# A change to a kernel

A Trainium2 kernel in raw Bass for eight cores. Each change is traced through the code before it is run; then its result is given, and at the end why.

## The inputs

From the reference program:

~~~python
kernel_name = 'mk_seq_postln_d1_jaxref_1024_29d540'
~~~

The reference program's inputs, by name, type and shape, before any split over the cores:

~~~text
L0_attn_x: float32 [1, 16384, 1024]
L0_attn_qkv_w: float32 [1024, 3072]
L0_attn_qkv_b: float32 [3072]
L0_attn_rq_w: float32 [1024, 256]
L0_attn_rq_b: float32 [256]
L0_attn_rkv_w: float32 [1024, 512]
L0_attn_rkv_b: float32 [512]
L0_attn_rout_w: float32 [256, 1024]
L0_attn_rout_b: float32 [1024]
L0_attn_out_w: float32 [1024, 1024]
L0_attn_out_b: float32 [1024]
L0_attn_gl_w: float32 [64, 1]
L0_attn_gr_w: float32 [64, 1]
L0_ffn_router_w: float32 [16, 1024]
L0_ffn_correction_bias: float32 [16]
L0_ffn_gate_w: float32 [16, 1024, 256]
L0_ffn_up_w: float32 [16, 1024, 256]
L0_ffn_down_w: float32 [16, 256, 1024]
L0_ffn_shared_gate_w: float32 [2048, 1024]
L0_ffn_shared_up_w: float32 [2048, 1024]
L0_ffn_shared_down_w: float32 [1024, 2048]
~~~

## The kernel

This version passes the check below. Parts that the changes do not touch are left out, as marked.

~~~python
import numpy as np
import concourse.bass as bass
import concourse.mybir as mybir
from concourse.alu_op_type import AluOpType as OP
from concourse.bass_utils import run_bass_kernel_spmd
from contextlib import ExitStack
F32 = mybir.dt.float32
BF16 = mybir.dt.bfloat16
I32 = mybir.dt.int32
U32 = mybir.dt.uint32
AF = mybir.ActivationFunctionType
AXX = mybir.AxisListType.X
# ... lines 13 to 30 left out
SCRATCH = [("local_sp", [128, 8, 2048], BF16), ("y1_sp", [16, 128, 1024], F32),
           ("hs_sp", [16, 128, 16, 128], BF16),
# ... lines 33 to 35 left out
CONSTS_GE = [("rep16", [16, 8, 128]), ("glgr", [128, 16, 16]), ("latmask", [128, 16, 64])]
# ... lines 37 to 41 left out
def declare(nc, ctx):
# ... lines 43 to 55 left out
    k.cc = ExitStack()
    for nm, shp in CONSTS_SP:
        k.t[nm] = k.cc.enter_context(nc.sbuf_tensor(nm, shp, F32))
    for nm, shp in CONSTS_GE:
        k.t[nm] = k.cc.enter_context(nc.sbuf_tensor(nm, shp, BF16))
    for nm, shp, dt in [("rq_sb", [128, 2, 2048], BF16), ("rk_bd", [128, 2, 2, 64], BF16),
                        ("rv_bd", [128, 2, 2, 64], BF16)]:
        k.t[nm] = k.cc.enter_context(nc.sbuf_tensor(nm, shp, dt))
# ... lines 64 to 70 left out
    k.sem = lambda nm: ctx.enter_context(nc.semaphore(nm))
# ... lines 72 to 75 left out
    k.s_gu = [k.sem(f"gu_ld{i}") for i in range(4)]
# ... lines 77 to 83 left out
Y1ST_ALL = 16 * 8
KB = 1024
W0 = 229344 - 192 * KB
# ... lines 87 to 93 stand in the diff
    return (["q"] * 8 + (["kh"] * 8 + ["vh"] * 2 if c == 0 else []) + ["k"] * 8 + ["v"] * 8
            + ["rq"] * 2)
def pr_table():
# ... lines 97 to 108 left out
def phase0(k):
    nc, d, t = k.nc, k.d, k.t
    c0 = ExitStack()
    S = lambda n, s, dt: c0.enter_context(nc.sbuf_tensor(n, s, dt))
    PS = lambda n, s, dt: c0.enter_context(nc.psum_tensor(n, s, dt))
# ... lines 114 to 132 left out
    ps_pool = PS("ps_pool", [128, 512], F32)
    ps_pr = [PS(f"ps_pr{i}", [128, 512], F32) for i in range(2)]
    ps_sc = [PS(f"ps_sc{i}", [128, 512], F32) for i in range(2)]
    ps_bt = [PS(f"ps_bt{i}", [128, 512], BF16) for i in range(2)]
    ps_pv = PS("ps_pv", [128, 512], F32)
# ... lines 138 to 152 left out
    act_to = lambda n: max(a for a, _ in PR[:n + 1])
    dve_to = lambda n: max(v for _, v in PR[:n + 1])
    ITER = 32 + 4
    def units_of(slot, i):
# ... lines 157 to 160 left out
        if slot == 0:
            return list(enumerate(kinds)) if i == 0 else []
        lo, hi = n * i // 32, n * (i + 1) // 32
        return [(j, kinds[j]) for j in range(lo, hi)] if i < 32 else []
    def gpsimd_p0(e):
# ... lines 166 to 176 left out
        for nm_, _ in CONSTS_GE + CONSTS_GE0:
# ... lines 178 to 196 left out
    def sync_p0(e):
        for nm_, _ in CONSTS_SP + CONSTS_SP0:
            e.dma_start(out=t[nm_][:], in_=d[nm_ + "_in"]).then_inc(k.s_cst, 16)
        e.wait_ge(s_qkvw[3], 16)
        for nm_, _ in CONSTS_LATE:
# ... lines 202 to 370 left out
    def scalar_p0(e):
        def take_first(lo, hi):
            for b in range(lo, hi):
# ... lines 374 to 376 left out
                e.copy(out=dst, in_=ps_bt[b % 2][:].rearrange("p (n m) -> p n m", n=4)).then_inc(x0_ev, 1)
# ... lines 378 to 380 left out
        e.activation(out=t["rqb8"][:], in_=t["rqbt"][:], func=AF.Identity,
                     scale=0.125).then_inc(bias_ok, 1)
        def evict(c, j, kind):
# ... lines 384 to 393 left out
            ps = ps_pr[n % 2]
# ... lines 395 to 405 left out
            else:
                r = j - (34 if c == 0 else 24)
                m = e.activation(out=t["rq_sb"][:, r, c * 512:(c + 1) * 512], in_=ps[:], func=AF.Identity,
                                 scale=0.125, bias=t["rqb8"][:, r:r + 1])
# ... lines 410 to 418 left out
        def take_values(c, g):
# ... lines 420 to 424 left out
            e.copy(out=local_sb[:, f, qt * 128:qt * 128 + 128], in_=ps_pv[:, 0:128]).then_inc(pv_ev, 1)
# ... lines 426 to 454 left out
    def vector_p0(e):
# ... lines 456 to 459 left out
        e.memset(t["rv_bd"][:], 0.0).then_inc(bd_zero, 1)
        e.wait_ge(k.s_cst, CST_ALL)
        e.wait_ge(s_late, 48)
        def evict(c, j, kind):
# ... lines 464 to 467 left out
            ps = ps_pr[n % 2]
# ... lines 469 to 473 left out
            elif kind == "k":
# ... lines 475 to 477 left out
                m = e.tensor_scalar(out=k_bd[c % 2][64:128, r, 1, 128:640], in0=ps[64:128, :],
                                    scalar1=t["qkvbt"][64:128, 8 + r:9 + r], scalar2=None, op0=OP.add,
                                    op1=OP.bypass)
            else:
                r = j - (16 if kind == "vh" else 26 if c == 0 else 16)
                mt, nh = (-1, r) if kind == "vh" else divmod(r, 2)
                if kind == "v" and r == 0 and c >= 2:
                    e.wait_ge(pv_mm, 32 * (c - 1))
                m = e.tensor_tensor(out=v_sb[c % 2][:, 1 + mt, nh * 512:(nh + 1) * 512], in0=ps[:],
                                    in1=t["vbrep"][:, nh * 512:(nh + 1) * 512], op=OP.add)
# ... lines 488 to 503 left out
        def norms(c, g):
# ... lines 505 to 508 left out
            if c == 0 and g < 8:
                e.tensor_scalar(out=rvv[:, G % 4, :], in0=rvv[:, G % 4, :], scalar1=t["rowflag"][:, 0:1],
                                scalar2=None, op0=OP.mult, op1=OP.bypass)
# ... lines 512 to 514 left out
            for hh in range(2):
                v = e.tensor_scalar(out=pn_b[:, G % 3, hh * 256:(hh + 1) * 256],
                                    in0=p_b[:, G % 2, hh * 256:(hh + 1) * 256],
                                    scalar1=rvv[:, G % 4, hh:hh + 1], scalar2=None, op0=OP.mult,
# ... lines 519 to 526 left out
        for slot in range(5):
# ... lines 528 to 530 left out
            for i in range(ITER if slot else 1):
# ... lines 532 to 543 left out
                if slot == 4 and i == 8:
                    n = pr_base(4) + 3
                    for hh in range(2):
                        o = 64 * hh
                        e.wait_ge(pr_mm, n + hh + 1)
                        m = e.tensor_tensor(
                            out=t["rv_bd"][o:o + 64, :, hh, :],
                            in0=ps_pr[(n + hh) % 2][o:o + 64, 0:256].rearrange("p (f h x) -> p f h x", f=2,
                                                                               h=2)[:, :, hh, :],
                            in1=t["rvb"][o:o + 64, :].rearrange("p (f h x) -> p f h x", f=2,
                                                                h=2)[:, :, hh, :], op=OP.add)
# ... lines 555 to 570 left out
GEN_CHUNK = 21
def phase1(k):
    nc, d, t = k.nc, k.d, k.t
    AT = lambda n, s, dt, off: nc.alloc_sbuf_tensor_at(n, s, dt, offset=off)
    k.gu = AT("gu", [128, 16, 2, 8, 128], BF16, GU_OFF)
    k.y1fm = AT("y1fm", [128, 8, 2048], BF16, Y1FM_OFF)
    k.ps_lg = k.ctx.enter_context(nc.psum_tensor("ps_lg", [128, 512], F32))
    c1 = ExitStack()
    S = lambda n, s, dt: c1.enter_context(nc.sbuf_tensor(n, s, dt))
    PS = lambda n, s, dt: c1.enter_context(nc.psum_tensor(n, s, dt))
    outw = AT("outw", [128, 8, 1024], BF16, W0)
    localre = AT("localre", [128, 2, 8, 512], BF16, W0 + 16 * KB)
    remote = AT("remote", [128, 8, 512], BF16, W0 + 32 * KB)
    mixed = [AT("mixed0", [128, 8, 512], BF16, W0 + 40 * KB), AT("mixed1", [128, 8, 512], BF16, GU_OFF + 56 * KB)]
    xres = AT("xres", [128, 2, 1024], F32, HST_OFF)
    y0b = AT("y0b", [128, 2, 1024], F32, HST_OFF + 8 * KB)
    C = W0 + 48 * KB
    y1f = AT("y1f", [128, 2, 1024], F32, C)
    outbrep = AT("outbrep", [128, 1024], F32, C + 8 * KB)
    routw = AT("routw", [128, 2, 1024], BF16, C + 12 * KB)
    lsc = AT("lsc", [128, 2, 8, 64], F32, C + 16 * KB)
    pm_sb = AT("pm_sb", [128, 2, 512], F32, C + 20 * KB)
    lpn = AT("lpn", [128, 2, 8, 64], BF16, C + 24 * KB)
    lpT = AT("lpT", [128, 2, 512], BF16, C + 26 * KB)
    d_bf = AT("d_bf", [128, 2, 512], BF16, C + 28 * KB)
    y1bf = S("y1bf", [128, 2, 1024], BF16)
    latout = S("latout", [128, 2, 512], BF16)
    lmax = S("lmax", [128, 2, 8], F32)
    lsum = S("lsum", [128, 2, 8], F32)
    tf_sb = S("tf_sb", [16, 512], BF16)
    bnst = S("bnst1", [128, 2, 12], F32)
# ... lines 602 to 609 stand in the diff
    s_xres = [k.sem(f"xres{i}") for i in range(2)]
    gen_act, gen_dve = k.sem("gen_act"), k.sem("gen_dve")
    sc_mm, lex, lnm = k.sem("lsc_mm"), k.sem("lex"), k.sem("lnm")
# ... lines 613 to 618 stand in the diff
    g_sc = lambda c, p: GEN_CHUNK * c + p
    g_pv = lambda c, f: GEN_CHUNK * c + 2 + f
    g_ro = lambda c, o: GEN_CHUNK * c + 4 + o
    g_gz = lambda c: GEN_CHUNK * c + 12
# ... lines 623 to 633 left out
    def gpsimd_p1(e):
        e.dma_start(out=routw[:], in_=R3(d["rout_w"])).then_inc(k.s_routw, 16)
        e.dma_start(out=outw[:], in_=R3(d["out_w"])).then_inc(k.s_outw, 16)
        for i, (j0, j1) in enumerate(GU_GROUPS[:3]):
            e.dma_start(out=k.gu[:, j0:j1].rearrange("p j a b x -> p j (a b x)"),
                        in_=d["gu_in"][:, j0:j1]).then_inc(k.s_gu[i], 16)
        e.wait_ge(s_outb, 16)
        for T in range(16):
            e.wait_ge(s_xres[T % 2], 16 * (T // 2 + 1))
            e.tensor_tensor(out=xres[:, T % 2, :], in0=xres[:, T % 2, :], in1=outbrep[:], op=OP.add
                            ).then_inc(xo, 1)
            half = slice(3072 * (T % 2), 3072 * (T % 2) + 3072)
# ... lines 646 to 648 left out
            if T >= 8:
                part = slice(2048 * (T - 8), 2048 * (T - 8) + 2048)
# ... lines 651 to 653 left out
    def sync_p1(e):
        def load_local(c):
            if c >= 2:
                e.wait_ge(mix, 8 * (c - 1))
            e.dma_start(out=localre[:, c % 2], in_=d["local_sp"][:, :, c * 512:(c + 1) * 512]
# ... lines 659 to 667 left out
        for T in range(16):
# ... lines 669 to 672 left out
                load_x(T + 2)
            e.wait_ge(y1f_ok, T + 1)
            e.dma_start(out=d["y1_sp"][T], in_=y1f[:, T % 2, :]).then_inc(k.s_y1st[T % 2], 16)
# ... lines 676 to 698 stand in the diff
                gq = 4 * c + 2 * p + q
                for fh in range(2):
                    m = e.matmul(o[:, 256 * q + 128 * fh:256 * q + 128 * fh + 128],
                                 t["rq_sb"][:, fh, gq * 128:(gq + 1) * 128],
                                 t["rk_bd"][:, fh].rearrange("p a b -> p (a b)"), start=False,
                                 stop=(q == 1 and fh == 1))
            m.then_inc(sc_mm, 1)
        def lat_turns(c):
            m_ = tr_lat(c)
            free_tr(m_)
            for p in range(2):
                e.wait_ge(lnm, 2 * c + p + 1)
# ... lines 711 to 717 stand in the diff
        def lat_values(c):
            e.wait_ge(tr_ev, tr_lat(c) + 1)
# ... lines 720 to 726 stand in the diff
                e.wait_ge(gen_act, GEN[g_pv(c, 1)][0])
                if c == 0:
                    e.wait_ge(k.s_routw, 16)
            for of in range(lo, hi):
# ... lines 731 to 737 stand in the diff
            n = g_gz(c)
            e.wait_ge(gen_act, GEN[g_ro(c, 7)][0])
# ... lines 740 to 749 stand in the diff
            e.wait_ge(gen_act, GEN[g_gz(c)][0])
# ... lines 751 to 757 stand in the diff
            if mt == 0:
                e.wait_ge(mix, 8 * (b + 1))
            if T == 0:
                e.wait_ge(k.s_outw, 16)
            for nh in range(2):
                if T >= 1:
                    e.wait_ge(y0, 2 * T - 1 + nh)
                for cc in range(8):
                    m = e.matmul(ps_out[nh][:], mixed[b % 2][:, cc, mt * 128:(mt + 1) * 128],
                                 outw[:, cc, nh * 512:(nh + 1) * 512], start=(cc == 0), stop=(cc == 7))
                m.then_inc(out_mm, 1)
        def turns(T):
            m_ = tr_y1(T)
# ... lines 771 to 777 stand in the diff
            e.wait_ge(tr_ev, tr_y1(T) + 1)
            if T == 0:
                e.wait_ge(k.s_routerw, 16)
            for c in range(8):
# ... lines 782 to 789 stand in the diff
                lat_scores(c, 1)
            if s >= 2:
                turns(T0 - 1)
            if B:
                outs(T0)
            if A:
                lat_turns(c)
                lat_values(c)
            if B:
# ... lines 799 to 833 stand in the diff
            e.activation(out=lsc[:, p], in_=lsc[:, p], func=AF.Exp).then_inc(lex, 1)
# ... lines 835 to 858 stand in the diff
            e.activation(out=lnv[:, T:T + 1], in_=mv[:, T, 1:2], func=AF.Ln, bias=t["epsv"][:, 0:1])
            e.drain()
            e.activation(out=rstd[:, T:T + 1], in_=lnv[:, T:T + 1], func=AF.Exp, scale=-0.5)
            e.drain()
            e.activation(out=nmr[:, T:T + 1], in_=negm[:, T:T + 1], func=AF.Identity,
                         scale=rstd[:, T:T + 1]).then_inc(ln, 1)
            e.drain()
            if T >= 2:
                e.wait_ge(k.s_y1st[T % 2], 16 * (T // 2))
            e.activation(out=y1f[:, T % 2, :], in_=y0b[:, T % 2, :], func=AF.Identity,
                         scale=rstd[:, T:T + 1], bias=nmr[:, T:T + 1]).then_inc(y1f_ok, 1)
# ... lines 870 to 880 stand in the diff
                exps(c, 1)
            if s >= 2:
                norm(T0 - 1)
# ... lines 884 to 906 stand in the diff
            e.tensor_tensor(out=lsc[:, p], in0=ps, in1=lmax[:, p, :].unsqueeze(2).broadcast_to([128, 8, 64]),
                            op=OP.subtract).then_inc(gen_dve, 1)
        def lat_norm(c, p):
            L = 2 * c + p
            e.wait_ge(lex, L + 1)
            e.tensor_reduce(out=lsum[:, p, :], in_=lsc[:, p], axis=AXX, op=OP.add)
# ... lines 913 to 915 left out
            if c == 0 and p == 0:
                for q in range(2):
                    e.tensor_scalar(out=lsum[:, p, 4 * q:4 * q + 4], in0=lsum[:, p, 4 * q:4 * q + 4],
                                    scalar1=t["latflag"][:, q:q + 1], scalar2=None, op0=OP.mult,
# ... lines 920 to 923 left out
            e.tensor_tensor(out=lpn[:, p], in0=lsc[:, p],
                            in1=lsum[:, p, :].unsqueeze(2).broadcast_to([128, 8, 64]), op=OP.mult
                            ).then_inc(lnm, 1)
        def mixes(c, f0):
            if f0 == 0:
                e.wait_ge(gen_act, GEN[g_ro(c, 7)][0])
                e.wait_ge(s_lre[c % 2], 16 * (c // 2 + 1))
                if c >= 2:
                    e.wait_ge(out_mm, 8 * (c - 1))
            for f in (f0, f0 + 1):
                e.tensor_tensor(out=d_bf[:, f % 2, :], in0=localre[:, c % 2, f, :], in1=remote[:, f, :],
                                op=OP.subtract)
            e.drain()
# ... lines 937 to 943 stand in the diff
            for f in (f0, f0 + 1):
                e.tensor_tensor(out=mixed[c % 2][:, f, :], in0=pm_sb[:, f % 2, :], in1=remote[:, f, :],
                                op=OP.add).then_inc(mix, 1)
        def post(T):
# ... lines 948 to 950 left out
            for nh in range(2):
                e.wait_ge(out_mm, 2 * T + nh + 1)
                e.tensor_tensor(out=y0b[:, T % 2, nh * 512:(nh + 1) * 512], in0=ps_out[nh][:],
                                in1=xres[:, T % 2, nh * 512:(nh + 1) * 512], op=OP.add).then_inc(y0, 1)
# ... lines 955 to 960 left out
            e.tensor_scalar(out=negm[:, T:T + 1], in0=mv[:, T, 0:1], scalar1=-1.0, scalar2=None,
                            op0=OP.mult, op1=OP.bypass).then_inc(agg, 1)
        def norm(T):
            e.wait_ge(ln, T + 1)
            if T >= 2:
                e.wait_ge(tr_mm, tr_y1(T - 2) + 1)
# ... lines 967 to 974 stand in the diff
                lat_sub(c, 1)
            if s >= 2:
                norm(T0 - 1)
            if B:
                post(T0)
            if A:
                lat_norm(c, 0)
# ... lines 982 to 1003 stand in the diff
        blk.scalar(scalar_p1)
        blk.sync(sync_p1)
        blk.gpsimd(gpsimd_p1)
    c1.close()
    k.cc.close()
def ffn(k):
    nc, d, t = k.nc, k.d, k.t
    cf = ExitStack()
    AT = lambda n, s, dt, off: nc.alloc_sbuf_tensor_at(n, s, dt, offset=off)
    gu, y1fm = k.gu, k.y1fm
    wxs = [AT(f"wxs{i}", [128, 15 * 6144 + 512], BF16, W0 + 1024 * i) for i in range(12)]
    hst = AT("hst", [128, 2, 16, 2, 128], BF16, HST_OFF)
    sdw = AT("sdw", [128, 16, 1024], BF16, W0)
    hsr = AT("hsr", [128, 4, 16, 128], BF16, W0 + 36 * KB)
    y1r = AT("y1r", [128, 4, 1024], F32, W0 + 52 * KB)
    cg = [AT(f"cg{i}", [128, 4, 1024], F32, W0 + 72 * KB + 16 * KB * i) for i in range(NCG)]
# ... lines 1020 to 1022 left out
    rstd, nmr, negm, lnv = (AT(n, [128, 16], F32, L + 320 + 64 * i)
                            for i, n in enumerate(("rstd", "nmr", "negm", "lnv")))
# ... lines 1025 to 1041 left out
    sco, scor, sb, maskd = (AT(n, [128, 16, 16], F32, L + 1024 * i)
                            for i, n in enumerate(("sco", "scor", "sb", "maskd")))
# ... lines 1044 to 1048 left out
    gsum, cge, cgt, grank, gmask = (AT(n, [128, 16, 4], F32, L + 10752 + 256 * i)
                                    for i, n in enumerate(("gsum", "cge", "cgt", "grank", "gmask")))
# ... lines 1051 to 1054 left out
    tm, ne, ntl, st = (AT(n, [128, 16], F32, L + 13824 + 64 * i)
                       for i, n in enumerate(("tm", "ne", "ntl", "st")))
    posf, tilf = (AT(n, [128, 4, 16], F32, L + 14080 + 256 * i) for i, n in enumerate(("posf", "tilf")))
    ohp = AT("ohp", [128, 2, 4, 128], BF16, L + 4096)
    oht = AT("oht", [128, 2, 4, 2, NT], BF16, L + 4096 + 2048)
    ps = [cf.enter_context(nc.psum_tensor(f"ps{i}", [128, 512], F32)) for i in range(4)]
    tr = [cf.enter_context(nc.psum_tensor(f"tr{i}", [128, 1024], BF16)) for i in range(3)]
    psd = [[ps[0], ps[1]], [ps[2], ps[3]]]
    s_rc, s_lo, s_sdw = k.sem("rc_ld"), k.sem("lo_ld"), k.sem("sdw_ld")
    s_hst = [k.sem(f"hs_st{i}") for i in range(2)]
    s_wx = [k.sem(f"wx_ld{i}") for i in range(5)]
    EXPERTS = [(0, 6), (6, 8), (8, 10), (10, 11), (11, 16)]
    FIRST = {x0: g for g, (x0, _) in enumerate(EXPERTS)}
# ... lines 1068 to 1074 left out
        k.sem(n) for n in ("sco_ok", "keep_ok", "pos_mm", "te_ok", "inv_ok", "inv_mm", "tok_ok"))
    sg_mm, su_mm, ssilu, sh = (k.sem(n) for n in ("sg_mm", "su_mm", "ssilu", "sh"))
# ... lines 1077 to 1080 left out
    def gpsimd_f(e):
        e.dma_start(out=lo[:], in_=d["lo_in"]).then_inc(s_lo, 16)
        for i in (3,):
            j0, j1 = GU_GROUPS[i]
            e.dma_start(out=gu[:, j0:j1].rearrange("p j a b x -> p j (a b x)"),
                        in_=d["gu_in"][:, j0:j1]).then_inc(k.s_gu[i], 16)
# ... lines 1087 to 1091 left out
        def gather(i):
            if i >= 3:
                e.wait_ge(xt_mm, i - 2)
# ... lines 1095 to 1101 stand in the diff
                load_view(g, c)
        e.wait_ge(tok_ok, 1)
        for i in range(NT):
# ... lines 1105 to 1108 left out
        for T in range(16):
# ... lines 1110 to 1116 left out
    def sync_f(e):
# ... lines 1118 to 1125 left out
                            ).then_inc(s_wx[g], 16)
        def load_shared(g):
            e.dma_start(out=sdw[:, 4 * g:4 * g + 4].rearrange("p a b -> p (a b)"),
# ... lines 1129 to 1143 stand in the diff
            e.wait_ge(s, 16 * 4)
        e.wait_ge(k.s_sdb, 16 * 8)
        for c in range(4):
# ... lines 1147 to 1152 left out
        def load_hidden(T):
            e.dma_start(out=hsr[:, T % 4], in_=d["hs_sp"][T]).then_inc(s_hsr[T % 4], 16)
# ... lines 1155 to 1170 left out
        for T in range(16):
# ... lines 1172 to 1182 left out
    def tensor_f(e):
# ... lines 1184 to 1193 left out
        def invert(T):
            e.wait_ge(inv_ok, T + 1)
            for kk in range(4):
                m = e.matmul(k.ps_lg[:, 0:2 * NT], ohp[:, T % 2, kk, :],
                             oht[:, T % 2, kk].rearrange("p a b -> p (a b)"),
# ... lines 1199 to 1205 stand in the diff
                m = e.matmul(ps[n % 2][:], gu[:, j, 0, c, :], y1fm[:, c, b * 512:(b + 1) * 512],
                             start=(c == 0), stop=(c == 7))
            m.then_inc(sg_mm, 1)
            if n >= 2:
                e.wait_ge(sh, n - 1)
            for c in range(8):
# ... lines 1212 to 1221 stand in the diff
                invert(n - 20)
            gate_up(n)
        base = {}
# ... lines 1225 to 1234 left out
        def x_transposes(i):
# ... lines 1236 to 1238 left out
            for c in range(8):
                m = e.transpose(tr[i % 2][:, c * 128:(c + 1) * 128], xr[i % 3][:, c * 128:(c + 1) * 128],
                                t["ident"][:])
            m.then_inc(xt_mm, 1)
        def expert_gate_up(i):
# ... lines 1244 to 1251 stand in the diff
            for c in range(8):
                m = expert_matmul(ps[i % 2][:], xT[:, i % 2, c, :], i, 512 * c, c == 0, c == 7)
            m.then_inc(gu_mm, 1)
        def h_transposes(i):
# ... lines 1256 to 1258 left out
            for c in range(2):
                m = e.transpose(tr[2][:, c * 128:(c + 1) * 128], h2[:, i % 2, c * 128:(c + 1) * 128],
                                t["ident"][:])
            m.then_inc(ht_mm, 1)
        def expert_down(i):
# ... lines 1264 to 1267 left out
            for nh in range(2):
                for c in range(2):
                    m = expert_matmul(ps[2 + nh][:], hT[:, i % 2, c, :], i, 4096 + c * 1024 + nh * 512,
# ... lines 1271 to 1291 left out
        for T in range(16):
# ... lines 1293 to 1298 left out
                                 start=(c == 0), stop=(c == 15))
            m.then_inc(sd_mm, 1)
    def scalar_f(e):
# ... lines 1302 to 1308 stand in the diff
            e.activation(out=sgs[:, n % 2, :], in_=ps[n % 2][:], func=AF.Silu).then_inc(ssilu, 1)
        def take_x(i):
            e.wait_ge(xt_mm, i + 1)
            if i >= 2:
                e.wait_ge(gu_mm, i - 1)
            e.copy(out=xT[:, i % 2].rearrange("p n m -> p (n m)"), in_=tr[i % 2][:]).then_inc(xt_ev, 1)
        def expert_silu(i):
# ... lines 1316 to 1318 left out
            e.activation(out=sg2[:, i % 2, :], in_=ps[i % 2][:, 0:256], func=AF.Silu).then_inc(rsilu, 1)
        take_x(0)
        for i in range(NT + 2):
# ... lines 1322 to 1325 left out
            if i >= 2:
# ... lines 1327 to 1330 left out
                e.copy(out=yb[:, j % 2, 0:512], in_=ps[2][:]).then_inc(yea, 1)
        for T in range(16):
# ... lines 1333 to 1335 left out
            e.activation(out=rstd[:, T:T + 1], in_=lnv[:, T:T + 1], func=AF.Exp, scale=-0.5)
            e.drain()
            e.activation(out=nmr[:, T:T + 1], in_=negm[:, T:T + 1], func=AF.Identity,
                         scale=rstd[:, T:T + 1])
            e.drain()
            y = y1r[:, T % 4, :]
            e.activation(out=y, in_=y, func=AF.Identity, scale=rstd[:, T:T + 1],
# ... lines 1343 to 1353 stand in the diff
                            op=OP.mult).then_inc(sh, 1)
        def spread(a, axis):
            return a.unsqueeze(axis).broadcast_to([128, 16, 16])
        def scores():
            e.wait_ge(sco_ok, 1)
            e.tensor_scalar(out=scor[:], in0=sco[:], scalar1=0.5, scalar2=0.5, op0=OP.mult, op1=OP.add)
            e.drain()
            e.tensor_tensor(out=sb[:], in0=scor[:], in1=spread(t["corr"][:], 1), op=OP.add)
            e.drain()
            sb4 = sb[:].rearrange("p t (g e) -> p t g e", e=4)
            for pi, (i, j) in enumerate([(0, 1), (0, 2), (0, 3), (1, 2), (1, 3), (2, 3)]):
                e.tensor_tensor(out=prs[:, :, pi, :], in0=sb4[:, :, :, i], in1=sb4[:, :, :, j], op=OP.add)
# ... lines 1366 to 1371 left out
        def groups():
            for gi in range(4):
# ... lines 1374 to 1378 left out
                if gi == 0:
                    e.tensor_reduce(out=gr, in_=cgt[:, :, 1:4], axis=AXX, op=OP.add)
                elif gi == 3:
                    e.tensor_reduce(out=gr, in_=cge[:, :, 0:3], axis=AXX, op=OP.add)
                else:
                    e.tensor_reduce(out=gr, in_=cge[:, :, 0:gi], axis=AXX, op=OP.add)
                    e.tensor_reduce(out=tm[:], in_=cgt[:, :, gi + 1:4], axis=AXX, op=OP.add)
                    e.drain()
                    e.tensor_tensor(out=gr, in0=gr, in1=tm[:].unsqueeze(2), op=OP.add)
                e.drain()
        def masked():
# ... lines 1390 to 1393 left out
            e.tensor_scalar(out=cge[:], in0=gmask[:], scalar1=1e30, scalar2=-1e30, op0=OP.mult, op1=OP.add)
            for g in range(4):
                gm = gmask[:, :, g:g + 1].broadcast_to([128, 16, 4])
                e.tensor_tensor(out=maskd[:, :, 4 * g:4 * g + 4], in0=sb[:, :, 4 * g:4 * g + 4], in1=gm,
                                op=OP.mult)
            e.drain()
            for g in range(4):
                gm = cge[:, :, g:g + 1].broadcast_to([128, 16, 4])
                e.tensor_tensor(out=maskd[:, :, 4 * g:4 * g + 4], in0=maskd[:, :, 4 * g:4 * g + 4],
                                in1=gm, op=OP.add)
# ... lines 1404 to 1407 left out
        def chosen():
# ... lines 1409 to 1419 left out
            e.tensor_tensor(out=tmp[:], in0=oh[:, 0], in1=oh[:, 1], op=OP.add)
            e.tensor_tensor(out=slot[:], in0=oh[:, 2], in1=oh[:, 3], op=OP.add)
            e.drain()
            e.tensor_tensor(out=keepb[:], in0=tmp[:], in1=slot[:], op=OP.add).then_inc(keep_ok, 1)
            e.drain()
        def weights():
            wk = t["wk"]
            for kk in range(4):
                e.tensor_tensor(out=tmp[:], in0=oh[:, kk], in1=scor[:], op=OP.mult)
                e.drain()
                e.tensor_reduce(out=wk[:, kk, :], in_=tmp[:], axis=AXX, op=OP.add)
                e.drain()
            e.tensor_reduce(out=tm[:], in_=wk[:].rearrange("p k t -> p t k"), axis=AXX, op=OP.add)
            e.drain()
            e.tensor_scalar(out=tm[:], in0=tm[:], scalar1=1e-20, scalar2=None, op0=OP.add, op1=OP.bypass)
# ... lines 1435 to 1437 left out
            e.tensor_tensor(out=wk[:], in0=wk[:], in1=tm[:].unsqueeze(1).broadcast_to([128, 4, 16]),
                            op=OP.mult)
        def starts():
            e.wait_ge(pos_mm, 1)
            e.tensor_reduce(out=ne[:], in_=k.ps_lg[:, 0:256].rearrange("p (t e) -> p e t", e=16), axis=AXX,
                            op=OP.add)
# ... lines 1444 to 1446 left out
            e.tensor_reduce(out=ntl[:], in_=tmp[:], axis=AXX, op=OP.add)
            e.drain()
            e.tensor_tensor(out=tmp[:], in0=rc[:, 32:288].rearrange("p (a b) -> p a b", b=16),
                            in1=spread(ntl[:], 1), op=OP.mult)
            e.drain()
            e.tensor_reduce(out=st[:], in_=tmp[:], axis=AXX, op=OP.add)
            e.drain()
            e.tensor_tensor(out=endt[:], in0=st[:], in1=ntl[:], op=OP.add)
            e.tensor_scalar(out=tm[:], in0=st[:], scalar1=128.0, scalar2=None, op0=OP.mult, op1=OP.bypass)
            e.drain()
            e.tensor_tensor(out=slot[:], in0=k.ps_lg[:, 256:512].rearrange("p (t e) -> p t e", e=16),
                            in1=spread(tm[:], 1), op=OP.add)
            e.drain()
        def slots():
            for kk in range(4):
                e.tensor_tensor(out=tmp[:], in0=oh[:, kk], in1=slot[:], op=OP.mult)
                e.drain()
                e.tensor_reduce(out=slotf[:, kk, :], in_=tmp[:], axis=AXX, op=OP.add)
                e.drain()
            e.tensor_copy(out=t["slotu"][:], in_=slotf[:])
            e.tensor_scalar(out=tilf[:], in0=slotf[:], scalar1=1.0 / 128.0, scalar2=-63.5 / 128.0,
                            op0=OP.mult, op1=OP.add)
            e.drain()
            e.tensor_scalar(out=tilf[:], in0=tilf[:], scalar1=8388608.0, scalar2=None, op0=OP.add,
                            op1=OP.bypass)
            e.drain()
            e.tensor_scalar(out=tilf[:], in0=tilf[:], scalar1=-8388608.0, scalar2=None, op0=OP.add,
                            op1=OP.bypass)
            e.drain()
            e.scalar_tensor_tensor(out=posf[:], in0=tilf[:], scalar=-128.0, in1=slotf[:], op0=OP.mult,
                                   op1=OP.add)
            e.drain()
        def invert(T):
# ... lines 1480 to 1487 left out
            e.tensor_scalar(out=o[:, :, 1, :], in0=o[:, :, 0, :], scalar1=float(T), scalar2=None,
                            op0=OP.mult, op1=OP.bypass)
            e.drain()
            e.tensor_scalar(out=o[:, :, 0, :], in0=o[:, :, 0, :], scalar1=rc[:, 367:368], scalar2=None,
                            op0=OP.mult, op1=OP.bypass).then_inc(inv_ok, 1)
        def tokens():
# ... lines 1494 to 1496 left out
            e.scalar_tensor_tensor(out=tef[:], in0=k.ps_lg[:, NT:2 * NT], scalar=128.0, in1=tef[:],
                                   op0=OP.mult, op1=OP.add)
            e.drain()
            e.tensor_copy(out=tok[:], in_=tef[:]).then_inc(tok_ok, 1)
        def tile_experts():
# ... lines 1502 to 1505 left out
            for x in range(1, 15):
                e.scalar_tensor_tensor(out=tef[:], in0=i79, scalar=endt[:, x:x + 1], in1=tef[:],
                                       op0=OP.is_ge, op1=OP.add)
                e.drain()
            e.tensor_scalar(out=teo[:], in0=tef[:], scalar1=6144.0, scalar2=None, op0=OP.mult,
                            op1=OP.bypass)
            e.drain()
# ... lines 1513 to 1519 stand in the diff
            if 18 <= n < 34:
                invert(n - 18)
            if n == 36:
                tokens()
        for i in range(NT + 2):
            if i < NT:
# ... lines 1526 to 1528 left out
                e.tensor_tensor(out=h2[:, i % 2, :], in0=sg2[:, i % 2, :], in1=ps[i % 2][:, 256:512],
                                op=OP.mult).then_inc(hm, 1)
            if 1 <= i <= NT:
# ... lines 1532 to 1535 left out
                e.tensor_copy(out=hT[:, j % 2].rearrange("p n m -> p (n m)"), in_=tr[2][:, 0:256]
                              ).then_inc(ht_ev, 1)
            if i >= 2:
# ... lines 1539 to 1542 left out
                e.tensor_copy(out=yb[:, j % 2, 512:1024], in_=ps[3][:]).then_inc(yed, 1)
        for T in range(16):
# ... lines 1545 to 1547 left out
            for nh in range(2):
                h = y1r[:, T % 4, nh * 512:(nh + 1) * 512]
                m = e.tensor_tensor(out=h, in0=psd[T % 2][nh][:], in1=h, op=OP.add)
# ... lines 1551 to 1553 left out
            for p in range(4):
                m = e.scalar_tensor_tensor(out=y, in0=cg[T % NCG][:, p, :], scalar=t["wk"][:, p, T:T + 1],
                                           in1=y, op0=OP.mult, op1=OP.add)
# ... lines 1557 to 1564 left out
            e.tensor_scalar(out=negm[:, T:T + 1], in0=mv[:, T, 0:1], scalar1=-1.0, scalar2=None,
                            op0=OP.mult, op1=OP.bypass).then_inc(agg2, 1)
# ... lines 1567 to 1581 left out
def _host_consts():
    NEG = np.float32(NEGF)
    jj = np.arange(128)
    qq = np.arange(128)[:, None]
    maskA = np.where(jj[None, :] >= qq, 0.0, NEG).astype(np.float32)
    maskB = np.where(jj[None, :] < qq, 0.0, NEG).astype(np.float32)
# ... lines 1588 to 1591 left out
    rep16 = np.zeros((16, 8, 128), np.float32)
    for f in range(8):
        rep16[2 * f, f, 0:64] = 0.5
        rep16[2 * f + 1, f, 64:128] = 0.5
# ... lines 1596 to 1607 left out
    return maskAB, maskA, maskB, ident, zpool, rep16, rc, lo
def make_in_maps(inputs):
# ... lines 1610 to 1612 left out
    maskAB, maskA, maskB, ident, zpool, rep16, rc, lo = _host_consts()
    gl = f32c(inputs["L0_attn_gl_w"])[:, 0]
    gr = f32c(inputs["L0_attn_gr_w"])[:, 0]
    glgr = np.zeros((128, 16, 16), np.float32)
    for s, g in enumerate((gl, gr)):
        for f in range(8):
            glgr[0:64, 8 * s + f, 2 * f] = g
            glgr[64:128, 8 * s + f, 2 * f + 1] = g
# ... lines 1621 to 1628 left out
    gu = np.ascontiguousarray(np.stack([sg, su], 2).reshape(128, 16, 2048))
    sdw = np.ascontiguousarray(
        f32c(inputs["L0_ffn_shared_down_w"]).reshape(1024, 16, 128).transpose(2, 1, 0).reshape(128, 16384))
    base = {
# ... lines 1633 to 1640 left out
        "gu_in": gu,
# ... lines 1642 to 1644 left out
        "rep16_in": rep16,
# ... lines 1646 to 1666 left out
    for c in range(8):
        t0 = c * 2048
# ... lines 1669 to 1695 left out
~~~

## The check

Each version is built for the chip and then run in the instruction-level simulator with its race detector on. The run must end, and the outputs must be finite and agree with the reference within bounds. A version can fail by a data race, a semaphore race, a deadlock, NaN or inf, wrong values, a read of memory that it has not written, or a refusal by the build. The simulator fills memory that was never written with NaN and refuses most reads of bytes that still belong to an earlier tile.

## Change 1, to the kernel above

~~~diff
--- before.py
+++ after.py
@@ -87,7 +87,10 @@
 GU_OFF = W0 + 80 * KB
 Y1FM_OFF = W0 + 144 * KB
 HST_OFF = W0 + 176 * KB
-GU_GROUPS = [(0, 4), (4, 9), (9, 14), (14, 16)]
+GU_GROUPS = [(0, 4), (4, 9), (9, 12), (12, 16)]
+NF = 8
+LATER = [(j, 3) for j in range(NF)] + [(j, b) for j in range(NF, 16) for b in range(4)]
+NL = len(LATER)
 RN = 4
 NCG = 6
 def proj_units(c):
@@ -602,8 +605,12 @@
     mv = S("mv1", [128, 16, 2], F32)
     negm, lnv, rstd, nmr = (S(n, [128, 16], F32) for n in ("negm1", "lnv1", "rstd1", "nmr1"))
     assert nc.sbuf_base <= W0
-    gen = [PS(f"gen{i}", [128, 512], F32) for i in range(3)]
-    tr = [PS(f"tr1{i}", [128, 1024], BF16) for i in range(2)]
+    gen = [PS(f"gen{i}", [128, 512], F32) for i in range(2)]
+    tr = PS("tr1", [128, 1024], BF16)
+    ps_fg, ps_fu = PS("ps_fg", [128, 512], F32), PS("ps_fu", [128, 512], F32)
+    fst = AT("fst", [128, 2, 4, 2, 128], BF16, GU_OFF + 48 * KB)
+    fth = AT("fth", [128, 512], F32, GU_OFF + 52 * KB)
+    fgu = AT("fgu", [128, 512], F32, GU_OFF + 54 * KB)
     ps_out = [PS(f"ps_out{i}", [128, 512], F32) for i in range(2)]
     s_outb = k.sem("outb_ld")
     s_lre = [k.sem(f"lre{i}") for i in range(2)]
@@ -613,6 +620,8 @@
     tr_mm, tr_ev = k.sem("tr_mm"), k.sem("tr_ev")
     pv_mm, ro_mm, gz_mm, rep_mm = (k.sem(n) for n in ("lpv_mm", "ro_mm", "gz_mm", "rep_mm"))
     out_mm, xo, y0, agg, ln = (k.sem(n) for n in ("out_mm", "xo", "y0", "agg", "ln_ok"))
+    fg_mm, fu_mm, fth_ok, fgu_ok, fh_ok = (k.sem(n) for n in ("fg_mm", "fu_mm", "fth_ok", "fgu_ok", "fh_ok"))
+    s_fst = [k.sem(f"fst{i}") for i in range(2)]
     y1b_ok, y1f_ok, mix = k.sem("y1b_ok"), k.sem("y1f_ok"), k.sem("mix")
     GEN = gen_table()
     act_of = lambda n: max(a for a, _ in GEN[:n + 1])
@@ -676,23 +685,31 @@
             e.wait_ge(y1b_ok, T + 1)
             e.dma_start(out=d["y1b_sp"][T * 128:(T + 1) * 128, :], in_=y1bf[:, T % 2, :]
                         ).then_inc(k.s_ybst[T % 2], 16)
+            if T >= 4:
+                q = T - 4
+                b, jj = divmod(q, 4)
+                e.wait_ge(fh_ok, 2 * (q + 1))
+                e.dma_start(out=d["hs_sp"][4 * b:4 * b + 4, :, 2 * jj:2 * jj + 2, :].rearrange("t p c x -> p t c x"),
+                            in_=fst[:, q % 2]).then_inc(s_fst[q % 2], 16)
         for s in k.s_y1st + k.s_ybst:
             e.wait_ge(s, Y1ST_ALL)
+        for s in s_fst:
+            e.wait_ge(s, 16 * 6)
     def tensor_p1(e):
         def free_gen(n):
-            if n >= 3:
-                a, v = GEN[n - 3]
+            if n >= 2:
+                a, v = GEN[n - 2]
                 if a:
                     e.wait_ge(gen_act, a)
                 if v:
                     e.wait_ge(gen_dve, v)
         def free_tr(m):
-            if m >= 2:
-                e.wait_ge(tr_ev, m - 1)
+            if m >= 1:
+                e.wait_ge(tr_ev, m)
         def lat_scores(c, p):
             n = g_sc(c, p)
             free_gen(n)
-            o = gen[n % 3]
+            o = gen[n % 2]
             mask = t["latmask"][:, 4 * c + 2 * p:4 * c + 2 * p + 2, :].unsqueeze(2).broadcast_to([128, 2, 4, 64])
             e.matmul(o[:], t["ident"][:], mask, start=True, stop=False)
             for q in range(2):
@@ -711,7 +728,7 @@
                 for q in range(2):
                     for fh in range(2):
                         o = 512 * fh + 256 * p + 128 * q
-                        m = e.transpose(tr[m_ % 2][:, o:o + 128],
+                        m = e.transpose(tr[:, o:o + 128],
                                         lpn[:, p, 4 * q + 2 * fh:4 * q + 2 * fh + 2, :].rearrange(
                                             "p a b -> p (a b)"), t["ident"][:])
             m.then_inc(tr_mm, 1)
@@ -720,7 +737,7 @@
             for fh in range(2):
                 n = g_pv(c, fh)
                 free_gen(n)
-                e.matmul(gen[n % 3][:], t["rv_bd"][:, fh].rearrange("p a b -> p (a b)"), lpT[:, fh, :],
+                e.matmul(gen[n % 2][:], t["rv_bd"][:, fh].rearrange("p a b -> p (a b)"), lpT[:, fh, :],
                          start=True, stop=True).then_inc(pv_mm, 1)
         def remotes(c, lo, hi):
             if lo == 0:
@@ -731,7 +748,7 @@
                 n = g_ro(c, of)
                 free_gen(n)
                 for lc in range(2):
-                    m = e.matmul(gen[n % 3][:], routw[:, lc, of * 128:(of + 1) * 128], latout[:, lc, :],
+                    m = e.matmul(gen[n % 2][:], routw[:, lc, of * 128:(of + 1) * 128], latout[:, lc, :],
                                  start=(lc == 0), stop=(lc == 1))
                 m.then_inc(ro_mm, 1)
         def gates(c):
@@ -740,10 +757,10 @@
             e.wait_ge(s_lre[c % 2], 16 * (c // 2 + 1))
             free_gen(n)
             for f in range(8):
-                e.matmul(gen[n % 3][0:16, :], t["glgr"][:, f, :], localre[:, c % 2, f, :],
+                e.matmul(gen[n % 2][0:16, :], t["glgr"][:, f, :], localre[:, c % 2, f, :],
                          start=(f == 0), stop=False)
             for f in range(8):
-                m = e.matmul(gen[n % 3][0:16, :], t["glgr"][:, 8 + f, :], remote[:, f, :],
+                m = e.matmul(gen[n % 2][0:16, :], t["glgr"][:, 8 + f, :], remote[:, f, :],
                              start=False, stop=(f == 7))
             m.then_inc(gz_mm, 1)
         def reps(c, lo, hi):
@@ -751,7 +768,7 @@
             for f in range(lo, hi):
                 n = g_rep(c, f)
                 free_gen(n)
-                e.matmul(gen[n % 3][:], t["rep16"][:, f, :], tf_sb[:], start=True, stop=True
+                e.matmul(gen[n % 2][:], t["rep16"][:, f, :], tf_sb[:], start=True, stop=True
                          ).then_inc(rep_mm, 1)
         def outs(T):
             b, mt = divmod(T, 4)
@@ -771,7 +788,7 @@
             free_tr(m_)
             e.wait_ge(y1b_ok, T + 1)
             for c in range(8):
-                m = e.transpose(tr[m_ % 2][:, c * 128:(c + 1) * 128], y1bf[:, T % 2, c * 128:(c + 1) * 128],
+                m = e.transpose(tr[:, c * 128:(c + 1) * 128], y1bf[:, T % 2, c * 128:(c + 1) * 128],
                                 t["ident"][:])
             m.then_inc(tr_mm, 1)
         def logits(T):
@@ -782,8 +799,24 @@
                 m = e.matmul(k.ps_lg[:, T * 16:(T + 1) * 16], k.y1fm[:, c, T * 128:(T + 1) * 128],
                              t["routerw"][:, c, :], start=(c == 0), stop=(c == 7))
             m.then_inc(k.lg_mm, 1)
+        def gate_up(s, j):
+            n = NF * (s - 2) + j
+            if s == 2 and j in (0, 4):
+                e.wait_ge(k.s_gu[j // 4], 16)
+            x = slice(512 * (s - 2), 512 * (s - 1))
+            if n >= 1:
+                e.wait_ge(fgu_ok, n)
+            for cc in range(8):
+                m = e.matmul(ps_fg[:], k.gu[:, j, 0, cc, :], k.y1fm[:, cc, x], start=(cc == 0), stop=(cc == 7))
+            m.then_inc(fg_mm, 1)
+            if n >= 1:
+                e.wait_ge(fh_ok, n)
+            for cc in range(8):
+                m = e.matmul(ps_fu[:], k.gu[:, j, 1, cc, :], k.y1fm[:, cc, x], start=(cc == 0), stop=(cc == 7))
+            m.then_inc(fu_mm, 1)
         for s in range(6):
             A, B = s < 4, 1 <= s < 5
+            F = 2 <= s < 5
             c, T0 = s, 4 * (s - 1)
             if A:
                 lat_scores(c, 0)
@@ -799,35 +832,51 @@
                 outs(T0 + 1)
             if s >= 2:
                 logits(T0 - 1)
+            if F:
+                gate_up(s, 0)
             if A:
                 remotes(c, 0, 4)
             if B:
                 turns(T0)
+            if F:
+                gate_up(s, 1)
             if A:
                 remotes(c, 4, 8)
             if B:
                 logits(T0)
+            if F:
+                gate_up(s, 2)
             if A:
                 gates(c)
             if B:
                 outs(T0 + 2)
+            if F:
+                gate_up(s, 3)
             if A:
                 reps(c, 0, 2)
             if B:
                 turns(T0 + 1)
+            if F:
+                gate_up(s, 4)
             if A:
                 reps(c, 2, 4)
             if B:
                 outs(T0 + 3)
                 logits(T0 + 1)
+            if F:
+                gate_up(s, 5)
             if A:
                 reps(c, 4, 6)
             if B:
                 turns(T0 + 2)
+            if F:
+                gate_up(s, 6)
             if A:
                 reps(c, 6, 8)
             if B:
                 logits(T0 + 2)
+            if F:
+                gate_up(s, 7)
     def scalar_p1(e):
         def exps(c, p):
             e.wait_ge(gen_dve, GEN[g_sc(c, p)][1])
@@ -835,24 +884,24 @@
         def take_lat(c):
             m_ = tr_lat(c)
             e.wait_ge(tr_mm, m_ + 1)
-            e.copy(out=lpT[:].rearrange("p a b -> p (a b)"), in_=tr[m_ % 2][:]).then_inc(tr_ev, 1)
+            e.copy(out=lpT[:].rearrange("p a b -> p (a b)"), in_=tr[:]).then_inc(tr_ev, 1)
             for fh in range(2):
                 n = g_pv(c, fh)
                 e.wait_ge(pv_mm, 2 * c + fh + 1)
-                e.copy(out=latout[:, fh, :], in_=gen[n % 3][:]).then_inc(gen_act, 1)
+                e.copy(out=latout[:, fh, :], in_=gen[n % 2][:]).then_inc(gen_act, 1)
         def remotes(c, lo, hi):
             for of in range(lo, hi):
                 n = g_ro(c, of)
                 e.wait_ge(ro_mm, 8 * c + of + 1)
                 if of == 0 and c >= 1:
                     e.wait_ge(mix, 8 * c)
-                e.activation(out=remote[:, of, :], in_=gen[n % 3][:], func=AF.Identity,
+                e.activation(out=remote[:, of, :], in_=gen[n % 2][:], func=AF.Identity,
                              bias=t["routbt"][:, of:of + 1]).then_inc(gen_act, 1)
         def tanhs(c):
             e.wait_ge(gz_mm, c + 1)
             if c >= 1:
                 e.wait_ge(rep_mm, 8 * c)
-            e.activation(out=tf_sb[:], in_=gen[g_gz(c) % 3][0:16, :], func=AF.Tanh, scale=0.5
+            e.activation(out=tf_sb[:], in_=gen[g_gz(c) % 2][0:16, :], func=AF.Tanh, scale=0.5
                          ).then_inc(gen_act, 1)
         def norm(T):
             e.wait_ge(agg, T + 1)
@@ -870,11 +919,18 @@
         def take(T):
             m_ = tr_y1(T)
             e.wait_ge(tr_mm, m_ + 1)
-            e.copy(out=k.y1fm[:, :, T * 128:(T + 1) * 128], in_=tr[m_ % 2][:].rearrange(
+            e.copy(out=k.y1fm[:, :, T * 128:(T + 1) * 128], in_=tr[:].rearrange(
                 "p (n m) -> p n m", n=8)).then_inc(tr_ev, 1)
+        def half_gate(s, j):
+            n = NF * (s - 2) + j
+            e.wait_ge(fg_mm, n + 1)
+            if n >= 1:
+                e.wait_ge(fgu_ok, n)
+            e.activation(out=fth[:], in_=ps_fg[:], func=AF.Tanh, scale=0.5).then_inc(fth_ok, 1)
         e.wait_ge(k.s_eps, 1)
         for s in range(6):
             A, B = s < 4, 1 <= s < 5
+            F = 2 <= s < 5
             c, T0 = s, 4 * (s - 1)
             if A:
                 exps(c, 0)
@@ -884,23 +940,43 @@
                 take(T0 - 1)
             if A:
                 take_lat(c)
+            if F:
+                half_gate(s, 0)
+            if A:
                 remotes(c, 0, 4)
             if B:
                 norm(T0)
                 take(T0)
+            if F:
+                half_gate(s, 1)
             if A:
                 remotes(c, 4, 8)
+            if F:
+                half_gate(s, 2)
+            if A:
                 tanhs(c)
             if B:
                 norm(T0 + 1)
+            if F:
+                half_gate(s, 3)
+            if B:
                 take(T0 + 1)
+            if F:
+                half_gate(s, 4)
+            if B:
                 norm(T0 + 2)
+            if F:
+                half_gate(s, 5)
+            if B:
                 take(T0 + 2)
+            if F:
+                half_gate(s, 6)
+                half_gate(s, 7)
     def vector_p1(e):
         def lat_sub(c, p):
             L = 2 * c + p
             n = g_sc(c, p)
-            ps = gen[n % 3][:].rearrange("p (a b) -> p a b", b=64)
+            ps = gen[n % 2][:].rearrange("p (a b) -> p a b", b=64)
             e.wait_ge(sc_mm, L + 1)
             e.tensor_reduce(out=lmax[:, p, :], in_=ps, axis=AXX, op=OP.max)
             e.drain()
@@ -937,7 +1013,7 @@
             for f in (f0, f0 + 1):
                 n = g_rep(c, f)
                 e.wait_ge(rep_mm, 8 * c + f + 1)
-                e.scalar_tensor_tensor(out=pm_sb[:, f % 2, :], in0=gen[n % 3][:], scalar=0.5,
+                e.scalar_tensor_tensor(out=pm_sb[:, f % 2, :], in0=gen[n % 2][:], scalar=0.5,
                                        in1=d_bf[:, f % 2, :], op0=OP.add, op1=OP.mult
                                        ).then_inc(gen_dve, 1)
             e.drain()
@@ -967,8 +1043,22 @@
                 e.wait_ge(k.s_ybst[T % 2], 16 * (T // 2))
             e.tensor_scalar(out=y1bf[:, T % 2, :], in0=y0b[:, T % 2, :], scalar1=rstd[:, T:T + 1],
                             scalar2=nmr[:, T:T + 1], op0=OP.mult, op1=OP.add).then_inc(y1b_ok, 1)
+        def hidden(s, j):
+            n = NF * (s - 2) + j
+            q = n // 2
+            e.wait_ge(fth_ok, n + 1)
+            e.scalar_tensor_tensor(out=fgu[:], in0=fth[:], scalar=1.0, in1=ps_fg[:], op0=OP.add,
+                                   op1=OP.mult).then_inc(fgu_ok, 1)
+            e.drain()
+            e.wait_ge(fu_mm, n + 1)
+            if n % 2 == 0 and q >= 2:
+                e.wait_ge(s_fst[q % 2], 16 * (q // 2))
+            e.scalar_tensor_tensor(out=fst[:, q % 2, :, n % 2, :], in0=fgu[:].rearrange("p (a b) -> p a b", a=4),
+                                   scalar=0.5, in1=ps_fu[:].rearrange("p (a b) -> p a b", a=4),
+                                   op0=OP.mult, op1=OP.mult).then_inc(fh_ok, 1)
         for s in range(6):
             A, B = s < 4, 1 <= s < 5
+            F = 2 <= s < 5
             c, T0 = s, 4 * (s - 1)
             if A:
                 lat_sub(c, 0)
@@ -982,22 +1072,37 @@
                 lat_norm(c, 1)
             if B:
                 post(T0 + 1)
+            if F:
+                hidden(s, 0)
+            if B:
                 norm(T0)
-            if A:
-                mixes(c, 0)
+            if F:
+                hidden(s, 1)
+                hidden(s, 2)
             if B:
                 post(T0 + 2)
                 norm(T0 + 1)
+            if F:
+                hidden(s, 3)
+            if A:
+                mixes(c, 0)
+            if F:
+                hidden(s, 4)
             if A:
                 mixes(c, 2)
             if B:
                 post(T0 + 3)
+                norm(T0 + 2)
+            if F:
+                hidden(s, 5)
             if A:
                 mixes(c, 4)
-            if B:
-                norm(T0 + 2)
+            if F:
+                hidden(s, 6)
             if A:
                 mixes(c, 6)
+            if F:
+                hidden(s, 7)
     with nc.Block("p1", no_gpsimd_drain=True) as blk:
         blk.tensor(tensor_p1)
         blk.vector(vector_p1)
@@ -1095,7 +1200,7 @@
             e.indirect_dma_start(out=xr[i % 3][:], out_offset=None, in_=d["y1b_sp"],
                                  in_offset=bass.IndirectOffsetOnAxis(ap=tok[:, i:i + 1], axis=0)
                                  ).then_inc(s_xr[i % 3], 16)
-        for g, n in ((0, 0), (1, 16)):
+        for g, n in ((0, 0), (1, 4)):
             if n:
                 e.wait_ge(su_mm, n)
             for c in range(12):
@@ -1129,15 +1234,16 @@
                         in_=d["sdb_sp"][:, 4096 * g:4096 * g + 4096]).then_inc(s_sdw, 16)
         e.dma_start(out=rc[:], in_=d["rc_in"]).then_inc(s_rc, 16)
         for jj in range(8):
-            e.wait_ge(sh, 8 * (jj + 1))
-            e.dma_start(out=d["hs_sp"][:, :, 2 * jj:2 * jj + 2, :].rearrange("t p c x -> p t c x"),
-                        in_=hst[:, jj % 2]).then_inc(s_hst[jj % 2], 16)
+            t0 = 12 if jj < NF // 2 else 0
+            e.wait_ge(sh, 2 * (jj + 1) if jj < NF // 2 else NF + 8 * (jj + 1 - NF // 2))
+            e.dma_start(out=d["hs_sp"][t0:16, :, 2 * jj:2 * jj + 2, :].rearrange("t p c x -> p t c x"),
+                        in_=hst[:, jj % 2, t0:16]).then_inc(s_hst[jj % 2], 16)
             if jj == 4:
                 e.wait_ge(k.s_wb, 16 * 16)
                 for c in range(12):
                     load_view(2, c)
             if jj == 6:
-                e.wait_ge(su_mm, 56)
+                e.wait_ge(su_mm, 32)
                 for c in range(12):
                     load_view(3, c)
         for s in s_hst:
@@ -1199,7 +1305,7 @@
                              start=(T == 0 and kk == 0), stop=(T == 15 and kk == 3))
             m.then_inc(inv_mm, 1)
         def gate_up(n):
-            j, b = divmod(n, 4)
+            j, b = LATER[n]
             if n >= 2:
                 e.wait_ge(ssilu, n - 1)
             for c in range(8):
@@ -1212,10 +1318,11 @@
                 m = e.matmul(ps[2 + n % 2][:], gu[:, j, 1, c, :], y1fm[:, c, b * 512:(b + 1) * 512],
                              start=(c == 0), stop=(c == 7))
             m.then_inc(su_mm, 1)
-        firsts = {4 * j0: g for g, (j0, _) in enumerate(GU_GROUPS)}
-        for n in range(64):
-            if n in firsts:
-                e.wait_ge(k.s_gu[firsts[n]], 16)
+        for n in range(NL):
+            if n == NF:
+                e.wait_ge(k.s_gu[2], 16)
+            if LATER[n] == (12, 0):
+                e.wait_ge(k.s_gu[3], 16)
             if n == 13:
                 places()
             if 20 <= n < 36:
@@ -1244,8 +1351,8 @@
             if i in FIRST:
                 e.wait_ge(s_wx[FIRST[i]], 16 * 24 if i == 11 else 16 * 12)
             if i == 0:
-                e.wait_ge(ssilu, 64)
-                e.wait_ge(sh, 64)
+                e.wait_ge(ssilu, NL)
+                e.wait_ge(sh, NL)
             if i >= 2:
                 e.wait_ge(hm, i - 1)
             e.wait_ge(xt_ev, i + 1)
@@ -1302,7 +1409,7 @@
         e.wait_ge(k.lg_mm, 16)
         e.activation(out=sco[:].rearrange("p a b -> p (a b)"), in_=k.ps_lg[:, 0:256],
                      func=AF.Tanh, scale=0.5).then_inc(sco_ok, 1)
-        for n in range(64):
+        for n in range(NL):
             e.wait_ge(sg_mm, n + 1)
             if n >= 2:
                 e.wait_ge(sh, n - 1)
@@ -1343,11 +1450,11 @@
                          bias=nmr[:, T:T + 1]).then_inc(od, 1)
     def vector_f(e):
         def hidden(n):
-            j, b = divmod(n, 4)
+            j, b = LATER[n]
             e.wait_ge(ssilu, n + 1)
             e.wait_ge(su_mm, n + 1)
-            if n % 8 == 0 and n >= 16:
-                e.wait_ge(s_hst[(n // 8) % 2], 16 * (n // 16))
+            if j % 2 == 0 and j >= 4 and (b == 0 or j < NF):
+                e.wait_ge(s_hst[(j // 2) % 2], 16 * (j // 4))
             e.tensor_tensor(out=hst[:, (j // 2) % 2, 4 * b:4 * b + 4, j % 2, :],
                             in0=sgs[:, n % 2, :].rearrange("p (a b) -> p a b", a=4),
                             in1=ps[2 + n % 2][:].rearrange("p (a b) -> p a b", a=4),
@@ -1513,7 +1620,7 @@
             e.sem_inc(te_ok, 1)
         ROUTE = {1: scores, 3: groups, 5: masked, 7: chosen, 10: weights, 14: starts, 15: slots,
                  17: tile_experts}
-        for n in range(64):
+        for n in range(NL):
             hidden(n)
             if n in ROUTE:
                 ROUTE[n]()
~~~

### Trace

1. The diff in order, no judgement.
   - `GU_GROUPS` becomes (0,4),(4,9),(9,12),(12,16); `NF = 8`; `LATER` has 8 + 32 = 40 units.
   - p1 memory: `gen` 3 to 2, `tr` 2 to 1, new `ps_fg`, `ps_fu`; `fst`, `fth`, `fgu` at GU_OFF + 48, 52, 54 KB; seven semaphores.
   - `sync_p1`: store of `fst` to `hs_sp` for T >= 4, and end waits.
   - `tensor_p1`: depths 2 and 1, `gate_up(s, j)` for s = 2..4.
   - `scalar_p1`: `half_gate`. `vector_p1`: `hidden`; `mixes` moved.
   - ffn: thresholds 4, 32, `NL`; stores of `hst` cut to `t0:16`; `LATER` order; `hst` reuse wait.

2. SBUF placement. One j of `gu` is 2*8*128*2 = 4 KB, so p1's groups (j < 12) fill 0..48 KB of GU. `fst` is 2*4*2*128*2 = 4 KB (48..52), `fth` 2 KB (52..54), `fgu` 2 KB (54..56), `mixed1` 56..64. Nothing overlaps. Group 3 (48..64 KB) is loaded by `for i in (3,):` in ffn, after p1's block, whose sync engine has waited `e.wait_ge(s, 16 * 6)` on both `fst` semaphores; the compute reads and writes of these buffers are in p1's programs too.

3. PSUM. `ps_lg` 1, `gen` 2, `tr` 1 (1024 bf16 = 2 KB), `ps_fg` and `ps_fu` 2, `ps_out` 2: eight banks, the number that the Trainium skill's PSUM page gives.

4. Does `gate_up` read `y1fm` before it is written? At s = 2 it reads columns 0..511, tokens T = 0..3. It follows `logits(T0 - 1)` with T0 = 4, which waits `e.wait_ge(tr_ev, tr_y1(T) + 1)` for T = 3. Scalar takes T in order, so all four are in. At s = 4: columns 1024..1535, T = 8..11, after `logits(11)`. Weights: j 0..3 wait `s_gu[0]`, j 4..7 wait `s_gu[1]`.

5. The gate chain, n = 0, 1, 23. Gate matmul n waits `fgu_ok` n: vector has read `ps_fg` of n-1, after `fth_ok`, so scalar's read is done too. Up matmul waits `fh_ok` n, after vector's read of `ps_fu`. `half_gate` waits `fgu_ok` n before rewriting `fth`. `hidden` drains between writing and reading `fgu`. Bank conflicts: scalar and vector reads of `ps_fg` are chained by `fth_ok`, and TensorE writes `ps_fu` while others use `ps_fg`, another bank.
   Can `hidden(s, 2)` overwrite `fgu` while `hidden(s, 1)` still reads it? Both run on VectorE, whose queue the Trainium skill calls strict FIFO, and its VectorE page says the next op starts after the pipe empties. That page warns only that a read after a write needs more, and that pair has its `e.drain()`. The write-after-read remains a small worry only.

6. Arithmetic and operands: (tanh(g/2) + 1)*g*0.5*u equals silu(g)*u. Each `scalar_tensor_tensor` has one PSUM input; in the second, out, in0 and in1 are [128, 4, 128]. Legal.

7. `fst` ring. n = 4 (q = 2) waits `s_fst[0]` 16, store q = 0; q = 11 waits `s_fst[1]` 16*5, stores 1, 3, 5, 7, 9. Sync stores q = T - 4 after `fh_ok` 2(q+1). T = 4..15 gives twelve stores, six per slot: matches the end wait. With b = q//4 and jj = q%4 the destination is tokens 4b..4b+3, columns 2jj..2jj+1, agreeing with n = 8(s-2) + j.

8. Does sync's new wait lock the loop? At s = 2, T0 = 4: T = 4 needs `fh_ok` 2 (hidden 1, after `norm(4)`); T = 5 needs 4 (hidden 3, after `norm(5)`); T = 6 needs 6 (hidden 5, after `norm(6)`); T = 7 needs norm(7), first in s = 3, and 8. Hidden 4 of s = 2 needs store 0, made at T = 4; hidden 6 needs store 1 at T = 5. At s = 3, hidden 2 (q = 5) needs store 3 at T = 7: `norm(7)` precedes it. At s = 4, hidden 4 needs store 8 at T = 12, hidden 6 store 9 at T = 13: both precede. Scalar `norm(8)` needs the `y1_sp` store of T = 6, which sits behind hidden 3 of s = 2 only. Where the loop calls `load_local` is left out.

9. Engine order at s = 2 with two `gen` slots and one `tr`. Tensor: G0, remotes 0-4, turns(4), G1, remotes 4-8, logits(4), G2, gates, outs(6), G3, reps 0-2, turns(5), G4, reps 2-4, outs(7), logits(5), G5, reps 4-6, turns(6), G6, reps 6-8, logits(6), G7.
   - Remotes of = 2 needs remote 0 evicted; scalar does that after `half_gate` 0, which needs only G0.
   - turns(4) needs vector `norm(4)`, after hidden 0; scalar `norm(4)` follows remotes 0-4.
   - G2 needs hidden 1, whose tanh follows take(4).
   - turns(5) needs `norm(5)`, which vector runs before hidden 3; scalar's `norm(5)` follows tanhs, whose gates precede.
   - G4 needs hidden 3, whose tanh needs only G3. reps 2-4 need mixes 0, between hidden 3 and hidden 4.
   - turns(6) needs `norm(6)`, before hidden 5 and mixes 4; post(7) ahead of it needs outs(7), already issued.
   - reps 6-8 need mixes 4, after hidden 5, whose tanh needs only G5.
   No cycle. At s = 1 (no F) mixes 0 follows `norm(T0 + 1)`, reps 0-2 precede turns: fine. At s = 4 the latent part drops out and the remainder runs the same way.
   For `tr`, tensor and scalar both go T0-1, latent, T0, T0+1, T0+2, and `free_tr` waits for the previous take.

10. ffn `hst`. `LATER` n = 0..7 is j = n, b = 3; store jj < 4 waits 2(jj+1), moving tokens 12..15. For jj = 4 the wait is 16, covering j = 8, 9; jj = 7 waits 40 = `NL`. Reuse: j = 4 waits slot 0 at 16 (store 0), j = 8 at 32 (stores 0, 2), j = 14 at 48 on slot 1. Coverage of `hs_sp` with step 7 is complete and disjoint.

11. Expert weights over `gu`. Expert x starts at W0 + 12x KB. Experts 6, 7 cover 72..96 KB, j 0..3: su_mm >= 4 finishes them. Experts 8, 9 cover 96..120 KB, j 4..9: issued after sh 16, j <= 9 finished. Expert 10 covers 120..132 KB, j 10..12: su_mm >= 32 finishes j <= 13. The load of experts 11..15 is in left-out lines; the printed waits before it require all `hst` stores.

12. Routing in the shortened loop: places at 13, starts at 14, inverts to 35, `tokens` at 36, all below 40. `s_gu[2]` at n = 8 precedes j = 9; `s_gu[3]` precedes j = 12.

13. Weighing: no fault stands. The riskiest new access is the early overwrite of `gu` by expert weights and the `fst` ring; `for g, n in ((0, 0), (1, 4)):` with the new unit order, and `e.wait_ge(s_fst[q % 2], 16 * (q // 2))`, close them. The forecast is a pass, with residual doubt in the left-out lines and the undrained `fgu` rewrite.

Verdict before the run: it passes the check (chance of passing: 86 in 100).

### Result

The version was refused by the build.

~~~text
ValueError: Tensor name 'tr1' already used (TensorDebugInfo(tensor_name='tr1', format='NC', shape=VecI64([128, 1024])))
  line 1799, in kernel: nc = build()
  line 1687, in build: ffn(k)
  line 1166, in ffn: tr = [cf.enter_context(nc.psum_tensor(f"tr{i}", [128, 1024], BF16)) for i in range(3)]
~~~

## Trying a fix

The build refuses a second tensor named 'tr1', of shape [128, 1024]. The traceback stands in `ffn`, at `tr = [cf.enter_context(nc.psum_tensor(f"tr{i}", [128, 1024], BF16)) for i in range(3)]`, whose names are tr0, tr1 and tr2. The first holder is the change's `tr = PS("tr1", [128, 1024], BF16)` in `phase1`. Before the change that line built f"tr1{i}", so tr10 and tr11, which `ffn` never makes. `c1.close()` comes before `ffn`, yet the message shows that the name remains taken. A repair has to give phase 1's single buffer a name used nowhere else; the new line is the place, since the `tr` line of `ffn` was untouched. "tr10" was phase 1's own name in the passing version. The other new names, ps_fg, ps_fu, fst, fth and fgu, recur at no printed tensor declaration, and none of the new semaphore names recurs in print.

~~~diff
--- before.py
+++ after.py
@@ -607,5 +607,5 @@
     assert nc.sbuf_base <= W0
     gen = [PS(f"gen{i}", [128, 512], F32) for i in range(2)]
-    tr = PS("tr1", [128, 1024], BF16)
+    tr = PS("tr10", [128, 1024], BF16)
     ps_fg, ps_fu = PS("ps_fg", [128, 512], F32), PS("ps_fu", [128, 512], F32)
     fst = AT("fst", [128, 2, 4, 2, 128], BF16, GU_OFF + 48 * KB)
~~~

The name tr10 belonged to this phase in the passing version and differs from tr0, tr1 and tr2, so the refusal goes. Size and bank count stay the same: eight banks in phase 1. The name fault stopped the build before any simulation, so a race or a deadlock may still show, above all at the undrained rewrite of `fgu`, the `hs_sp` stores or the early expert weights. Left-out lines may hold another clash of names. Chance of passing: 77 in 100.

The patched version failed with a data race.

~~~text
RaceCondition: Single-core race (core 0)
WRITE(fgu_6139) without proper synchronization with prior op READ(fgu_6139) which is DVE instruction #862, but this WRITE is only synchronized with DVE instructions through #861.
Prior Instruction I-7788 : DVE TensorScalarPtr out=[dt.bfloat16@fst_6137_set+128:[[2048, 128], [256, 4], [1, 128]]] in=[dt.float32@fgu_6139_set:[[512, 128], [1, 512]], 0.5, dt.float32@ps_fu_set:[[512, 128], [1, 512]]] op0=AluOpType.mult reverse0=False op1=AluOpType.mult reverse1=False apply_transpose=False is_tensor_scalar_addr=False is_scalar_tensor_tensor=True is_tensor_tensor_scan=False negate_second_output=False  update:S[fh_ok]++1
[cut]
~~~

### A second try, on top of the first

The name fault is gone: the version builds, and a data race that it hid now shows. Step 5 named this pair but left it "a small worry only". The prior op, DVE #862, is the second instruction of phase 1's `hidden`: it reads `fgu`, writes `fst` and increments `fh_ok`. The new write of `fgu` is a later call's first instruction, ordered only after DVE through #861. Its wait on `fth_ok` does not help: `half_gate` waits for `fgu_ok`, which comes before that read. The only drain in `hidden` stands between its two instructions. `hidden(s, 1)` and `hidden(s, 2)` are adjacent, and only the drainless `norm(T0)` parts 0 and 1. A repair has to finish the previous read before every rewrite, so a drain ahead of the first instruction covers all calls.

~~~diff
--- before.py
+++ after.py
@@ -1048,4 +1048,5 @@
             q = n // 2
             e.wait_ge(fth_ok, n + 1)
+            e.drain()
             e.scalar_tensor_tensor(out=fgu[:], in0=fth[:], scalar=1.0, in1=ps_fg[:], op0=OP.add,
                                    op1=OP.mult).then_inc(fgu_ok, 1)
~~~

Every write of `fgu` now follows a drain that finishes the previous call's read; the existing drain still covers write to read. The drain waits only for earlier VectorE work, so it adds no edge to another engine and no count or space. `fth`, `ps_fg`, `ps_fu` and `fst` are guarded by `fgu_ok`, `fh_ok` and `s_fst`. The race may have hidden a later fault in phase 1, the `ffn` rings or left-out lines, which is the remaining doubt. Chance of passing: 84 in 100.

The patched version passed the check.

The run confirms both patches together: the build takes `tr10`, and the drain ahead of each `fgu` rewrite removes the reported race. Each first error went once its line was patched. The patched version was not run on a chip. It cures both faults and keeps the whole change. The drain also waits at n = 0, where no earlier `fgu` read exists. A drain at the end of `hidden` would serve too.

## Why change 1 failed

The rule that decides the refusal comes from the message: a tensor name given to `nc.psum_tensor`, as both are here, may be used once in the whole program, whatever scope has been closed. In the passing kernel the index that the list put after `tr1` kept phase 1's names apart from those of `ffn`; dropping the index removed that protection.

The second fault has another rule. A buffer that a compute instruction has read may be rewritten by a later compute instruction on the same engine only once that read has finished, and issue order alone does not show this to the check. A semaphore gives the order only if its increment is tied to that read or to something after it. `fgu_ok` is tied to the write of `fgu`, so the chain through `half_gate` to `fth_ok` cannot carry it. The kernel above had no `fgu`; the change brought in both the single buffer and its reuse.

On a chip. The build refuses this version, so no program exists and nothing reaches a chip.

The trace in hindsight. Step 3 counted eight banks rightly and stopped there. The string given to the allocator was not compared with the other allocations, and step 1 noted only that `tr` went "2 to 1". Expanding the formatted name in `ffn` next to the new line would have shown the clash; both lines are printed.

Step 5 found the rewrite of `fgu` and put it aside as "a small worry only". It rested on strict FIFO and the pipeline flush, although the Trainium skill's VectorE page calls that flush no data-visibility fence and says that a next op that is not held starts earlier. Step 13 kept the same doubt, yet said that no fault stands, which was false. The first try's run settled it: the check objected to this very pair, and the patched version orders it with a second `e.drain()`. Asking which wait or drain stands between the last read in one call of `hidden` and the first write in the next would have given the answer: inside `hidden` only the wait on `fth_ok`, whose chain does not include that read, and no drain.

To carry over. When a change turns an indexed list of tensors into one, or otherwise renames an allocation, expand every formatted name in all phases of the program and compare the strings; in this builder a closed scope did not free the name. For a single buffer reused on one engine, look between the last read and the next write, as well as between write and read, for a drain or for a wait whose count is tied to the earlier access or to a later compute instruction of that engine.
